# A change to a kernel

A Trainium2 kernel in raw Bass. Each change is traced through the code before it is run; then its result is given, and at the end why.

## The inputs

From the reference program:

~~~python
kernel_name = 'mk_seq_preln_d2_jaxref_r8_13ed7c'
~~~

The reference program's inputs, by name, type and shape:

~~~text
L0_attn_X: float32 [1, 1024, 256]
L0_attn_Wq: float32 [256, 256]
L0_attn_bq: float32 [256]
L0_attn_Wk: float32 [256, 256]
L0_attn_bk: float32 [256]
L0_attn_Wv: float32 [256, 256]
L0_attn_bv: float32 [256]
L0_attn_Wo: float32 [256, 256]
L0_attn_bo: float32 [256]
L0_ffn_gate_weight: float32 [128, 256]
L0_ffn_gate_up_proj: float32 [48, 192, 256]
L0_ffn_down_proj: float32 [48, 256, 96]
L0_ffn_old_to_new: int32 [128]
L1_attn_W_qkvz: float32 [256, 12288]
L1_attn_W_ba: float32 [256, 64]
L1_attn_conv_weight: float32 [8192, 1, 4]
L1_attn_A_log: float32 [32]
L1_attn_dt_bias: float32 [32]
L1_attn_norm_weight: float32 [128]
L1_attn_W_out: float32 [4096, 256]
L1_ffn_Wr: float32 [16, 256]
L1_ffn_bias: float32 [16]
L1_ffn_Wg: float32 [16, 256, 128]
L1_ffn_Wu: float32 [16, 256, 128]
L1_ffn_Wd: float32 [16, 128, 256]
L1_ffn_sWg: float32 [256, 128]
L1_ffn_sWu: float32 [256, 128]
L1_ffn_sWd: float32 [128, 256]
~~~

## The kernel

This version passes the check below. Parts that the changes do not touch are left out, as marked.

~~~python
from contextlib import ExitStack
import concourse.bass as bass
from concourse import mybir
F32 = mybir.dt.float32
BF16 = mybir.dt.bfloat16
I32 = mybir.dt.int32
U32 = mybir.dt.uint32
ALU = mybir.AluOpType
ACT = mybir.ActivationFunctionType
AX = mybir.AxisListType
P = 128
T = 1024
TT = T // P
D = 256
KD = D // P
LN_EPS = 1e-5
H0 = 16
DH = D // H0
SLOTS = ((0, 0), (0, 1), (1, 0), (1, 1), (0, 2), (2, 0), (1, 2))
MAXROW = len(SLOTS) * DH
NEG = -1e30
class Memory:
    def __init__(self, nc, ctx, tag):
        self.nc, self.ctx, self.tag, self.sems = nc, ctx, tag, []
        ctx.callback(self.release)
    def release(self):
        if self.sems:
            self.nc.clear_and_free_semaphores(self.sems)
            self.nc.all_engine_barrier()
    def sb(self, name, shape, dt=F32):
        return self.ctx.enter_context(self.nc.sbuf_tensor(f"{self.tag}_{name}", shape, dt))
    def ps(self, name, shape, dt=F32):
        return self.ctx.enter_context(self.nc.psum_tensor(f"{self.tag}_{name}", shape, dt))
# ... lines 34 to 40 stand in the diff
        block = ctx.enter_context(nc.Block())
# ... lines 42 to 53 stand in the diff
                pool.memset(t[:, :], 0.0).then_inc(filled, 1)
            pool.wait_ge(filled, 4)
            pool.affine_select(out=ident[:, :], in_=ident[:, :], compare_op=ALU.not_equal, fill=1.0,
                               base=0, pattern=[[-1, P]], channel_multiplier=1).then_inc(done, 1)
            pool.affine_select(out=ident_bf[:, :], in_=ident_bf[:, :], compare_op=ALU.not_equal, fill=1.0,
                               base=0, pattern=[[-1, P]], channel_multiplier=1).then_inc(done, 1)
            pool.affine_select(out=neg_upper[:, :], in_=neg_upper[:, :], compare_op=ALU.is_ge, fill=NEG,
                               base=0, pattern=[[-1, P]], channel_multiplier=1).then_inc(done, 1)
# ... lines 62 to 68 stand in the diff
        mv = m.sb("mv", [P, TT, 2])
        var = m.sb("var", [P, TT])
        power = m.sb("power", [P, TT])
        rstd = m.sb("rstd", [P, TT])
        turned = [m.ps(f"turned{i}", [P, 4 * P]) for i in range(4)]
        loaded, power_set, var_done = m.sem("loaded"), m.sem("power_set"), m.sem("var_done")
        stats_done, mv_done = m.sem("stats_done"), m.sem("mv_done")
        rstd_done, xn_done, turn_done, copy_done = (m.sem("rstd_done"), m.sem("xn_done"), m.sem("turn_done"),
                                                    m.sem("copy_done"))
        block = ctx.enter_context(nc.Block())
        if x_dram is not None:
# ... lines 80 to 85 stand in the diff
            pool.wait_ge(power_set, 1)
            pool.wait_ge(var_done, 1)
            pool.tensor_tensor(rstd[:, :], var[:, :], power[:, :], ALU.pow).then_inc(rstd_done, 1)
        @block.vector
        def _(dve):
            if x_dram is not None:
                dve.wait_ge(loaded, 16)
            for t in range(TT):
# ... lines 94 to 98 left out
            dve.tensor_scalar(var[:, :], mv[:, :, 1], LN_EPS, None, ALU.add).then_inc(var_done, 1)
            dve.wait_ge(rstd_done, 1)
            for t in range(TT):
                dve.tensor_scalar(xn[:, t, :], x[:, t, :], mv[:, t, 0:1], rstd[:, t:t + 1],
                                  ALU.subtract, ALU.mult).then_inc(xn_done, 1)
            for k in range(KD):
                dve.wait_ge(turn_done, 2 * k + 2)
                dve.tensor_copy(xn_t[:, k, 4 * P:8 * P], turned[2 * k + 1][:, :]).then_inc(copy_done, 1)
        @block.scalar
        def _(act):
            for k in range(KD):
                act.wait_ge(turn_done, 2 * k + 1)
                act.copy(xn_t[:, k, 0:4 * P], turned[2 * k][:, :]).then_inc(copy_done, 1)
        @block.tensor
        def _(pe):
            for k in range(KD):
                for half in range(2):
                    for j in range(4):
                        t = 4 * half + j
                        if k == 0:
                            pe.wait_ge(xn_done, t + 1)
# ... lines 120 to 148 stand in the diff
        rest = [scratch.sb(f"rest{i}", [P, T]) for i in range(2)]
        rest2 = scratch.sb("rest2", [P, T])
        half_bias = scratch.sb("half_bias", [P, 2, KD])
# ... lines 152 to 238 stand in the diff
            for u, (n, mt) in enumerate(UNITS):
# ... lines 240 to 259 stand in the diff
                    dve.wait_ge(split_s, 3 * u)
                dve.tensor_tensor(rest2[:, :], rest[u % 2][:, :], part[u][:, 0, :], ALU.subtract).then_inc(split_s, 1)
                dve.wait_ge(split_s, 3 * u + 1)
# ... lines 263 to 346 stand in the diff
                    mm.then_inc(st_mm, 1)
            def values(g, i):
                c, k, q0 = steps[i]
# ... lines 350 to 448 stand in the diff
INTER = 96
CAP = 96
SLOT_COUNT = EK * CAP
SHIFT = 14
FAR = 1 << 20
PAIR = 2
def router0_phase(nc, xn, xn_t, ident_bf, slot_far, slot_near, weight, gate_t, old_to_new, xb_dram,
                  cleared):
    with ExitStack() as ctx:
        m = Memory(nc, ctx, "r0")
# ... lines 459 to 466 left out
        before = m.sb("before", [P, P], BF16)
# ... lines 468 to 502 left out
        loaded, made, lg_mm, v, exp_s = m.sem("loaded"), m.sem("made"), m.sem("lg_mm"), m.sem("v"), m.sem("exp_s")
        chosen_s, turned_s, turned_c, count_mm = m.sem("chosen_s"), m.sem("turned_s"), m.sem("turned_c"), m.sem("count_mm")
        total_s, pos_mm, slots_s, sent, neg_s = (m.sem("total_s"), m.sem("pos_mm"), m.sem("slots_s"), m.sem("sent"),
                                                 m.sem("neg_s"))
        block = ctx.enter_context(nc.Block())
        @block.sync
        def _(sp):
            sp.dma_start(gate_sb[:, :, :], gate_t.rearrange("(k p) e -> p k e", p=P)).then_inc(loaded, 16)
            sp.dma_start(map_int[:, :], old_to_new.partition_broadcast(P)).then_inc(loaded, 16)
            sp.dma_start(map_col_int[:, :], old_to_new.rearrange("(p a) -> p a", a=1)).then_inc(loaded, 16)
        @block.gpsimd
        def _(pool):
# ... lines 515 to 519 left out
            pool.wait_ge(cleared, 16)
# ... lines 521 to 529 left out
        def _(pe):
            pe.wait_ge(loaded, 48)
# ... lines 532 to 536 left out
            for t in range(TT):
                pe.wait_ge(chosen_s, t + 1)
                pe.transpose(tr_ps[:, t, :], chosen[:, t, :], ident_bf[:, :]).then_inc(turned_s, 1)
            for t in range(TT):
                pe.wait_ge(turned_c, t + 1)
                pe.matmul(ct_ps[t // 4][:, t % 4, :], chosen_t[:, t, :], same[:, :], start=True, stop=True,
                          skip_group_check=True).then_inc(count_mm, 1)
            for t in range(TT):
                pe.wait_ge(total_s, t + 1)
                mm = pe.matmul(ps_ps[t // 4][:, t % 4, :], before[:, :], count[:, t, :], start=True, stop=(t == 0),
                               skip_group_check=True)
                if t:
                    mm = pe.matmul(ps_ps[t // 4][:, t % 4, :], ones[:, :], total[:, t - 1, :], start=False, stop=True,
                                   skip_group_check=True)
                mm.then_inc(pos_mm, 1)
        @block.scalar
        def _(act):
            for t in range(TT):
                act.wait_ge(neg_s, t + 1)
                act.activation(prob[:, t, :], logit[:, t, :], ACT.Exp, bias=neg_top[:, t:t + 1]).then_inc(exp_s, 1)
            for t in range(TT):
                act.wait_ge(turned_s, TT)
                act.copy(chosen_t[:, t, :], tr_ps[:, t, :]).then_inc(turned_c, 1)
# ... lines 560 to 631 left out
def experts0_phase(nc, ident, gu_t, down_t, xb_dram, y_dram):
    with ExitStack() as ctx:
        m = Memory(nc, ctx, "e0")
        NB = 8
# ... lines 636 to 645 left out
        loaded = [m.sem(f"loaded{i}") for i in range(NB)]
        stored = [m.sem(f"stored{i}") for i in range(NB)]
        xt_mm, xt_c, gu_mm, silu_s, h_s, y_mm, y_c = (m.sem("xt_mm"), m.sem("xt_c"), m.sem("gu_mm"), m.sem("silu_s"),
                                                      m.sem("h_s"), m.sem("y_mm"), m.sem("y_c"))
        block = ctx.enter_context(nc.Block())
# ... lines 651 to 670 left out
            def turn(g, j):
                n = g * NB + j
                pe.wait_ge(loaded[j], g * 48 + 48)
                pe.wait_ge(xt_c, n)
                for k in range(KD):
                    mm = pe.transpose(xt_ps[j % 2][:, k, :], xe[j][:, k * P:(k + 1) * P], ident[0:CAP, 0:CAP])
                mm.then_inc(xt_mm, 1)
# ... lines 678 to 758 left out
def combine0_phase(nc, x, slot_near, weight, y_dram):
    with ExitStack() as ctx:
        m = Memory(nc, ctx, "c0")
        NB = 16
        rows = m.sb("rows", [P, NB, D])
        got = [m.sem(f"got{i}") for i in range(NB)]
        used = m.sem("used")
        block = ctx.enter_context(nc.Block())
        @block.gpsimd
        def _(pool):
            for n in range(TT * TOPK):
                if n >= NB:
                    pool.wait_ge(used, n - NB + 1)
                pool.indirect_dma_start(rows[:, n % NB, :], None, y_dram,
                                        bass.IndirectOffsetOnAxis(ap=slot_near[:, n:n + 1], axis=0)).then_inc(got[n % NB], 16)
        @block.vector
        def _(dve):
            for n in range(TT * TOPK):
                t = n // TOPK
                dve.wait_ge(got[n % NB], 16 * (n // NB + 1))
                if n:
                    dve.wait_ge(used, n)
                dve.scalar_tensor_tensor(x[:, t, :], rows[:, n % NB, :], weight[:, n:n + 1], x[:, t, :],
                                         ALU.mult, ALU.add).then_inc(used, 1)
HK = 16
GR = 2
# ... lines 785 to 790 left out
C_G, C_EDGE, C_BETA, C_IN, C_BIN, C_OUT = range(NCOL)
# ... lines 792 to 803 left out
        loaded, mm_s, act_s, v, rows_s, turned, kept, keep_s = (m.sem("loaded"), m.sem("mm_s"), m.sem("act_s"), m.sem("v"),
                                                                m.sem("rows_s"), m.sem("turned"), m.sem("kept"),
                                                                m.sem("keep_s"))
        ready, clipped = m.sem("ready"), m.sem("clipped")
        block = ctx.enter_context(nc.Block())
# ... lines 809 to 825 left out
        def _(pool):
            pool.memset(flat("keep"), 1.0).then_inc(keep_s, 1)
            pool.wait_ge(keep_s, 1)
            pool.memset(q["keep"][:, :].rearrange("h (c i) -> h c i", i=CH)[:, :, 0:1], 0.0).then_inc(keep_s, 1)
            pool.wait_ge(keep_s, 2)
# ... lines 831 to 910 left out
        zero = m.sb("zero", [P, TT * P])
        s, zeroed, cleared = m.sem("s"), m.sem("zeroed"), m.sem("cleared")
        block = ctx.enter_context(nc.Block())
        @block.vector
        def _(dve):
            dve.memset(zero[:, :], 0.0).then_inc(zeroed, 1)
        @block.sync
        def _(sp):
            sp.wait_ge(zeroed, 1)
            for h in range(GR):
                sp.dma_start(blank_dram[h * TT:(h + 1) * TT].rearrange("t p n -> p t n"),
                             zero[:, :].rearrange("p (t n) -> p t n", n=P)).then_inc(cleared, 16)
            sp.wait_ge(cleared, 16 * GR)
# ... lines 924 to 950 left out
BL = 16
# ... lines 952 to 974 left out
def delta1_phase(nc, x, xn, xn_t, ident, w_qkvz, conv_w, norm_w, w_out, cols, gamma, rows_dram, kk_mask, level_masks,
                 eye_block, block_dram, solved_dram):
    with ExitStack() as ctx:
# ... lines 978 to 995 left out
        L = m.sb("L", [P, GR, TT, P])
        LT = [m.sb(f"LT{i}", [P, GR, TT, P]) for i in range(2)]
        A = [m.sb(f"A{i}", [P, GR, TT, P]) for i in range(2)]
        X = m.sb("X", [P, GR, TT, P])
# ... lines 1000 to 1017 left out
        big = [m.ps(f"big{i}", [P, 2, 512]) for i in range(4)]
        bank = [big[i // 2][:, i % 2, :] for i in range(8)]
        w_in = [m.sem(f"w_in{i}") for i in range(2)]
# ... lines 1021 to 1025 left out
        block = ctx.enter_context(nc.Block())
# ... lines 1027 to 1091 left out
            def turn(g, par):
                sp.wait_ge(s["out_mm"], g * 4 + 1)
                sp.dma_start(wo_sb[:, :, :], w_out[bass.ds(g * GR * DK, GR * DK), :].rearrange("(h p) n -> p h n", p=DK)
                             ).then_inc(s["wo_in"], 16)
# ... lines 1096 to 1409 left out
            def turn(g, par):
                for n in range(NB4):
                    act.wait_ge(s["turn_t"], g * NB4 + n + 1)
                    act.copy(quad(Y, n), bank[2 + n].rearrange("p (t n) -> p t n", n=P)).then_inc(s["turn_s"], 1)
# ... lines 1414 to 1456 left out
        def _(pool):
# ... lines 1458 to 1511 left out
            def gate(g, t):
# ... lines 1513 to 1516 left out
                part = y[:, t, :, :].rearrange("p h e -> p (h e)")
                pool.tensor_tensor(part, part, zs[:, t, :], ALU.mult).then_inc(s["yg_s"], 1)
                pool.wait_ge(s["yg_s"], n + 1)
            def norm(g, par, b):
                at = slice(4 * GR * b, 4 * GR * (b + 1))
# ... lines 1522 to 1532 left out
def router1_phase(nc, xn_t, weight, wr_t, bias):
    with ExitStack() as ctx:
# ... lines 1535 to 1548 left out
        loaded, made, lg_mm, neg_s, exp_s, v = (m.sem("loaded"), m.sem("made"), m.sem("lg_mm"), m.sem("neg_s"),
                                                m.sem("exp_s"), m.sem("v"))
        block = ctx.enter_context(nc.Block())
        @block.sync
        def _(sp):
            sp.dma_start(gate_sb[:, :, :], wr_t.rearrange("(k p) e -> p k e", p=P)).then_inc(loaded, 16)
            sp.dma_start(bias_row[:, :], bias.partition_broadcast(P)).then_inc(loaded, 16)
        @block.gpsimd
        def _(pool):
            pool.iota(iota_i[:, :], [[1, E1]], base=0, channel_multiplier=0).then_inc(made, 1)
        @block.tensor
        def _(pe):
            pe.wait_ge(loaded, 32)
            for t in range(TT):
                for k in range(KD):
                    mm = pe.matmul(lg_ps[:, t, :], xn_t[:, k, t * P:(t + 1) * P], gate_sb[:, k, :],
                                   start=(k == 0), stop=(k == KD - 1), skip_group_check=True)
            mm.then_inc(lg_mm, 1)
        @block.scalar
        def _(act):
            for t in range(TT):
                act.wait_ge(neg_s, 1)
                act.activation(prob[:, t, :], logit[:, t, :], ACT.Exp, bias=neg_top[:, t:t + 1],
                               accum_out=total[:, t:t + 1]).then_inc(exp_s, 1)
# ... lines 1573 to 1604 left out
def experts1_phase(nc, x, xn_t, weight, wg, wu, wd, swg, swu, swd):
    with ExitStack() as ctx:
# ... lines 1607 to 1613 left out
        loaded = [m.sem(f"loaded{i}") for i in range(2)]
        gu_mm, silu_s, h_s, y_mm, x_s = m.sem("gu_mm"), m.sem("silu_s"), m.sem("h_s"), m.sem("y_mm"), m.sem("x_s")
        block = ctx.enter_context(nc.Block())
# ... lines 1617 to 1622 left out
        def _(sp):
            def body(e, par):
                sp.wait_ge(y_mm, e * 4 + 4)
                shared = isinstance(e, int)
                for n, w in enumerate((swg, swu) if shared else (wg, wu)):
                    src = w if shared else w[bass.ds(e, 1), :, :].rearrange("a d i -> (a d) i")
                    sp.dma_start(up_w[par][:, n, :, :], src.rearrange("(k p) i -> p k i", p=P)).then_inc(loaded[par], 16)
                sp.dma_start(dn_w[par][:, :], swd if shared else wd[bass.ds(e, 1), :, :].rearrange("a i d -> (a i) d")
                             ).then_inc(loaded[par], 16)
            loop(sp, body)
        @block.tensor
        def _(pe):
            pe.sem_inc(y_mm, 8)
            pe.wait_ge(x_s, 1)
            pe.wait_ge(h_s, 1)
            def body(e, par):
                pe.wait_ge(loaded[par], e * 24 - 24 * par + 48)
# ... lines 1640 to 1647 left out
                for i in range(4):
# ... lines 1649 to 1651 left out
                    for r in range(2):
                        off = (2 * (i % 2) + r) * P
                        mm = pe.matmul(y_ps[i][:, r, :], h[:, par, i // 2, off:off + P], dn_w[par][:, :],
                                       start=True, stop=True, skip_group_check=True)
                    mm.then_inc(y_mm, 1)
            loop(pe, body)
        @block.scalar
        def _(act):
            def body(e, par):
                for c in range(2):
                    act.wait_ge(gu_mm, e * 2 + c + 1)
                    act.wait_ge(h_s, e * 2 + 1)
                    act.activation(act_g[:, c, :], gu_ps[c][:, 0, :], ACT.Silu).then_inc(silu_s, 1)
            loop(act, body)
        @block.vector
        def _(dve):
            dve.sem_inc(h_s, 1)
            dve.sem_inc(x_s, 1)
            def body(e, par):
# ... lines 1671 to 1673 left out
                for i in range(4):
                    dve.wait_ge(y_mm, e * 4 + i + 9)
                    for r in range(2):
                        t = 2 * i + r
                        ins = dve.scalar_tensor_tensor(x[:, t, :], y_ps[i][:, r, :], weight[:, t, bass.ds(e, 1)] if not
                                                       isinstance(e, int) else weight[:, t, e:e + 1], x[:, t, :],
                                                       ALU.mult, ALU.add)
                    ins.then_inc(x_s, 1)
            loop(dve, body)
def store_phase(nc, x, out):
    with ExitStack() as ctx:
        m = Memory(nc, ctx, "store")
        stored = m.sem("stored")
        block = ctx.enter_context(nc.Block())
        @block.sync
        def _(sp):
            sp.dma_start(out, x[:, :, :]).then_inc(stored, 16)
            sp.wait_ge(stored, 16)
def build(nc, a, out):
    with ExitStack() as ctx:
        m = Memory(nc, ctx, "all")
        x = m.sb("x", [P, TT, D])
        xn = m.sb("xn", [P, TT, D])
        xn_t = m.sb("xn_t", [P, KD, T])
        ident = m.sb("ident", [P, P])
        with ExitStack() as layer:
            l0 = Memory(nc, layer, "l0")
            ident_bf = l0.sb("ident_bf", [P, P], BF16)
            neg_upper = l0.sb("neg_upper", [P, P], BF16)
# ... lines 1703 to 1716 stand in the diff
            layernorm_phase(nc, "ln1", x, xn, xn_t, ident)
            router0_phase(nc, xn, xn_t, ident_bf, slot_far, slot_near, weight, a['L0_ffn_gate_weight'],
                          a['L0_ffn_old_to_new'], xb_dram, cleared)
            experts0_phase(nc, ident, a['L0_ffn_gate_up_proj'], a['L0_ffn_down_proj'], xb_dram, y_dram)
            combine0_phase(nc, x, slot_near, weight, y_dram)
        layernorm_phase(nc, "ln2", x, xn, xn_t, ident)
        with ExitStack() as layer:
            d = Memory(nc, layer, "l1")
# ... lines 1725 to 1729 left out
            block_dram = nc.dram_tensor("blocks_scratch", [NBLK, GR * TT, BL, BL], F32, kind="Internal").ap()
            solved_dram = nc.dram_tensor("solved_scratch", [GR * TT, P, P], F32, kind="Internal").ap()
            rows_dram = nc.dram_tensor("decay_rows_scratch", [2, HV, T], F32, kind="Internal").ap()
            gamma_dram = nc.dram_tensor("decay_tiles_scratch", [HV, TT], F32, kind="Internal").ap()
            gates1_phase(nc, xn_t, ident, a['L1_attn_W_ba'], a['L1_attn_A_log'], a['L1_attn_dt_bias'], cols, gamma,
# ... lines 1735 to 1773 left out
~~~

## The check

Each version is built for the chip and then run in the instruction-level simulator with its race detector on. The run must end, and the outputs must be finite and agree with the reference within bounds. A version can fail by a data race, a semaphore race, a deadlock, NaN or inf, wrong values, a read of memory that it has not written, or a refusal by the build. The simulator fills memory that was never written with NaN and refuses most reads of bytes that still belong to an earlier tile. The race detector takes semaphore waits and drains, with what follows from them, as order. Queue order serves between TensorE's matmuls and transposes, except in the row-tile case below; on another engine it does not order a compute instruction's write after an earlier compute instruction's read, whatever the distance. It also counts as data races, when nothing orders them, two engines on one PSUM bank and 32-partition quadrant, reads included; two matmuls from different row tiles of one tiling mode into one bank and quadrant; and two Pool instructions in which different Q7 cores both read or both write the same 16 partitions, the cores being counted from each operand's start partition. A wait on an engine's compute instruction covers its earlier compute instructions. Most reads of SBUF or PSUM bytes last written under another tensor's name are refused, padding included.

## Change 1, to the kernel above

~~~diff
--- before.py
+++ after.py
@@ -34,7 +34,7 @@
     def sem(self, name):
         self.sems.append(self.nc.alloc_semaphore(f"{self.tag}_{name}"))
         return self.sems[-1]
-def constants_phase(nc, ident, ident_bf, neg_upper, neg_lower, zero, xb_dram, cleared):
+def constants_phase(nc, ident, ident_bf, neg_upper, neg_lower, zero):
     with ExitStack() as ctx:
         m = Memory(nc, ctx, "const")
         filled, done, zeroed = m.sem("filled"), m.sem("done"), m.sem("zeroed")
@@ -42,12 +42,7 @@
         @block.vector
         def _(dve):
             dve.memset(zero[:, :], 0.0).then_inc(zeroed, 1)
-        @block.sync
-        def _(sp):
-            sp.wait_ge(zeroed, 1)
-            rows = xb_dram.rearrange("(p s) d -> p s d", p=P)
-            n = SLOT_COUNT // P
-            sp.dma_start(rows, zero[:, :].unsqueeze(1).broadcast_to([P, n, D])).then_inc(cleared, 16)
+            dve.wait_ge(zeroed, 1)
         @block.gpsimd
         def _(pool):
             for t in (ident, ident_bf, neg_upper, neg_lower):
@@ -62,7 +57,7 @@
             pool.affine_select(out=neg_lower[:, :], in_=neg_lower[:, :], compare_op=ALU.is_ge, fill=NEG,
                                base=0, pattern=[[1, P]], channel_multiplier=-1).then_inc(done, 1)
             pool.wait_ge(done, 4)
-def layernorm_phase(nc, tag, x, xn, xn_t, ident, x_dram=None):
+def layernorm_phase(nc, tag, x, xn, xn_t, ident, x_dram=None, behind=None):
     with ExitStack() as ctx:
         m = Memory(nc, ctx, tag)
         stats = m.sb("stats", [P, TT, 6])
@@ -80,6 +75,8 @@
             @block.sync
             def _(sp):
                 sp.dma_start(x[:, :, :], x_dram).then_inc(loaded, 16)
+                sp.wait_ge(loaded, 16)
+                behind(sp)
         @block.gpsimd
         def _(pool):
             pool.memset(power[:, :], -0.5).then_inc(power_set, 1)
@@ -120,29 +117,29 @@
                         mm = pe.transpose(turned[2 * k + half][:, j * P:(j + 1) * P],
                                           xn[:, t, k * P:(k + 1) * P], ident[:, :])
                     mm.then_inc(turn_done, 1)
-def attention0_phase(nc, x, xn, xn_t, ident, ident_bf, neg_upper, neg_lower, Wq, bq, Wk, bk, Wv, bv, Wo, bo,
-                     parts_dram):
+def attention0_phase(nc, x, xn, xn_t, ident, ident_bf, neg_upper, neg_lower, w_t, qk_bias, v_bias, o_bias, w_in, bias_in):
     with ExitStack() as ctx:
         m = Memory(nc, ctx, "a0")
-        NW = 4
-        w_t = m.sb("w_t", [P, NW, KD, D])
-        qk_bias = m.sb("qk_bias", [P, 2, KD])
-        v_bias = m.sb("v_bias", [P, D])
-        o_bias = m.sb("o_bias", [P, D])
         q_rows = m.sb("q_rows", [P, H0, T], BF16)
         k_rows = m.sb("k_rows", [P, H0, T], BF16)
         v_aug = m.sb("v_aug", [P, TT, H0, 32])
         neg_max = m.sb("neg_max", [P, H0, TT])
         max_rest = m.sb("max_rest", [P, 2, P])
-        max_part = m.sb("max_part", [P, 3, P], BF16)
+        max_part = m.sb("max_part", [P, 2, 3, P], BF16)
+        HALF = H0 // 2
+        HROW = HALF * TT
         big = [m.ps(f"big{i}", [P, 2, 512]) for i in range(4)]
         bank = [big[i // 2][:, i % 2, :] for i in range(8)]
-        w_in, bias_in, bias_half = m.sem("w_in"), m.sem("bias_in"), m.sem("bias_half")
-        qk_mm, first_s, split_s = m.sem("qk_mm"), m.sem("first_s"), m.sem("split_s")
-        ones_set, zero_set, sel_zero, sel_set = m.sem("ones_set"), m.sem("zero_set"), m.sem("sel_zero"), m.sem("sel_set")
+        bias_half, qk_mm, first_s, split_s = m.sem("bias_half"), m.sem("qk_mm"), m.sem("first_s"), m.sem("split_s")
+        ones_set, sel_zero, sel_set = m.sem("ones_set"), m.sem("sel_zero"), m.sem("sel_set")
         v_mm, v_out, turn_mm, rows_s = m.sem("v_mm"), m.sem("v_out"), m.sem("turn_mm"), m.sem("rows_s")
-        s_mm, s_max, max_turned, maxp, max_in = (m.sem("s_mm"), m.sem("s_max"), m.sem("max_turned"), m.sem("maxp"),
-                                                 m.sem("max_in"))
+        s_mm, s_max, max_turned, maxp = m.sem("s_mm"), m.sem("s_max"), m.sem("max_turned"), m.sem("maxp")
+        max_in = [m.sem(f"max_in{b}") for b in range(2)]
+        def send_maxima(sp, b):
+            sp.wait_ge(maxp, 4 * b + 4)
+            for j in range(3):
+                sp.dma_start(q_rows[MAXROW + j:MAXROW + j + 1, b * HALF:(b + 1) * HALF, :]
+                             .rearrange("a h (t q) -> a (h t) q", q=P), max_part[0:HROW, b, j, :]).then_inc(max_in[b], 16)
         blk_setup = ctx.enter_context(ExitStack())
         scratch = Memory(nc, blk_setup, "a0s")
         part = [scratch.sb(f"part{i}", [P, 3, T], BF16) for i in range(2 * KD)]
@@ -152,87 +149,94 @@
         select = scratch.sb("select", [P, 2, 8, 3, MAXROW], BF16)
         block = blk_setup.enter_context(nc.Block())
         UNITS = [(n, mt) for mt in range(KD) for n in range(2)]
+        unit_ps = [big[2], big[3], big[0], big[1]]
         @block.sync
         def _(sp):
-            for n, w in enumerate((Wq, Wk, Wv, Wo)):
-                sp.dma_start(w_t[:, n, :, :], w.rearrange("(k p) o -> p k o", p=P)).then_inc(w_in, 16)
-            sp.dma_start(qk_bias[:, 0, :], bq.rearrange("(m p) -> p m", p=P),
-                         allow_slow_non_contiguous=True).then_inc(bias_in, 16)
-            sp.dma_start(qk_bias[:, 1, :], bk.rearrange("(m p) -> p m", p=P),
-                         allow_slow_non_contiguous=True).then_inc(bias_in, 16)
-            sp.dma_start(v_bias[:, :], bv.partition_broadcast(P)).then_inc(bias_in, 16)
-            sp.dma_start(o_bias[:, :], bo.partition_broadcast(P)).then_inc(bias_in, 16)
+            send_maxima(sp, 0)
         @block.gpsimd
         def _(pool):
             pool.memset(select[:, :, :, :, :].rearrange("p n h j r -> p (n h j r)"), 0.0).then_inc(sel_zero, 1)
-            pool.memset(v_aug[:, :, :, DH:32], 1.0).then_inc(ones_set, 1)
             pool.wait_ge(sel_zero, 1)
             for n in range(2):
                 for r, slot in enumerate(SLOTS):
                     pool.tensor_copy(select[:, n, :, slot[n], r * DH:(r + 1) * DH],
                                      ident_bf[:, :].rearrange("p (h d) -> p h d", d=DH)).then_inc(sel_set, 1)
             pool.wait_ge(sel_set, 2 * len(SLOTS))
-            pool.memset(k_rows[96:P, :, :], 1.0).then_inc(ones_set, 1)
-            pool.wait_ge(ones_set, 2)
+            for i in range(4):
+                pool.memset(k_rows[96:P, 4 * i:4 * i + 4, :], 1.0).then_inc(ones_set, 1)
+            pool.wait_ge(ones_set, 4)
+            pool.memset(v_aug[:, :, :, DH:32], 1.0).then_inc(ones_set, 1)
+            pool.wait_ge(ones_set, 5)
         @block.tensor
         def _(pe):
-            pe.wait_ge(w_in, 16 * NW)
             for u, (n, mt) in enumerate(UNITS):
-                if u >= 2:
-                    pe.wait_ge(first_s, 2 * u - 2)
+                pe.wait_ge(w_in[n], 16)
                 for c in range(2):
                     for k in range(KD):
-                        mm = pe.matmul(big[2 + u % 2][:, c, :], w_t[:, n, k, mt * P:(mt + 1) * P],
+                        mm = pe.matmul(unit_ps[u][:, c, :], w_t[:, n, k, mt * P:(mt + 1) * P],
                                        xn_t[:, k, c * 512:(c + 1) * 512], start=(k == 0), stop=(k == KD - 1))
                 mm.then_inc(qk_mm, 1)
-            for t in range(TT):
-                if t >= 2:
-                    pe.wait_ge(v_out, t - 1)
+            def turn(h, n):
+                u = h // 8 * 2 + n
+                if h % 8 == 0:
+                    pe.wait_ge(split_s, 3 * u + 3)
+                if h == 0:
+                    pe.wait_ge(first_s, 2 * (2 + n) + 2)
+                    pe.wait_ge(sel_set, 2 * len(SLOTS))
+                else:
+                    pe.wait_ge(rows_s, 2 * h - 1 + n)
+                if n == 0 and 1 < h < TT + 2:
+                    pe.wait_ge(v_out, h - 1)
+                if n == 0 and h == HALF + 2:
+                    pe.wait_ge(maxp, 4)
+                for c in range(2):
+                    for j in range(3):
+                        mm = pe.matmul(big[n][0:MAXROW, c, :], select[:, n, h % 8, j, :],
+                                       part[u][:, j, c * 512:(c + 1) * 512], start=(j == 0), stop=(j == 2))
+                mm.then_inc(turn_mm, 1)
+            def scores(h, q):
+                i = h * TT + q
+                if q == 0:
+                    pe.wait_ge(rows_s, 2 * h + 2)
+                if i >= 2:
+                    pe.wait_ge(s_max, i - 1)
+                else:
+                    pe.wait_ge(first_s, 2 * i + 2)
+                width = (q + 1) * P
+                buf = big[2 + q % 2]
+                for c in range((width + 511) // 512):
+                    n = min(512, width - 512 * c)
+                    last = c == (width - 1) // 512
+                    pe.matmul(buf[:, c, 0:n], q_rows[0:MAXROW, h, q * P:(q + 1) * P], k_rows[0:MAXROW, h, c * 512:c * 512 + n],
+                              start=True, stop=not last, skip_group_check=True)
+                    if last:
+                        mm = pe.matmul(buf[:, c, n - P:n], ident_bf[:, :], neg_upper[:, :],
+                                       start=False, stop=True, skip_group_check=True)
+                mm.then_inc(s_mm, 1)
+            def values_of(t):
+                pe.wait_ge(w_in[2], 16)
+                pe.wait_ge(rows_s, 2 * t + 3)
                 for k in range(KD):
-                    mm = pe.matmul(bank[t % 2][:, 0:D], xn_t[:, k, t * P:(t + 1) * P], w_t[:, 2, k, :],
+                    mm = pe.matmul(bank[0][:, 0:D], xn_t[:, k, t * P:(t + 1) * P], w_t[:, 2, k, :],
                                    start=(k == 0), stop=(k == KD - 1))
                 mm.then_inc(v_mm, 1)
-            def turn(h):
-                for n in range(2):
-                    u = h // 8 * 2 + n
-                    if h % 8 == 0:
-                        pe.wait_ge(split_s, 3 * u + 3)
-                    if h == 0 and n == 0:
-                        pe.wait_ge(v_out, TT)
-                        pe.wait_ge(sel_set, 2 * len(SLOTS))
-                    if h:
-                        pe.wait_ge(rows_s, 2 * h - 1 + n)
-                    for c in range(2):
-                        for j in range(3):
-                            mm = pe.matmul(big[n][0:MAXROW, c, :], select[:, n, h % 8, j, :],
-                                           part[u][:, j, c * 512:(c + 1) * 512], start=(j == 0), stop=(j == 2))
-                    mm.then_inc(turn_mm, 1)
-            def scores(h):
-                pe.wait_ge(rows_s, 2 * h + 2)
-                if h == 0:
-                    pe.wait_ge(first_s, 4 * KD)
+            def turn_maxima(b):
+                pe.wait_ge(s_max, (b + 1) * HROW)
+                pe.wait_ge(rows_s, min(2 * ((b + 1) * HALF + 1) + 1, 2 * H0))
+                pe.transpose(bank[0][0:HROW, 0:P], neg_max[:, b * HALF:(b + 1) * HALF, :].rearrange("p h t -> p (h t)"),
+                             ident[:, :]).then_inc(max_turned, 1)
+            turn(0, 0)
+            turn(0, 1)
+            for h in range(H0):
                 for q in range(TT):
-                    i = h * TT + q
-                    if i >= 2:
-                        pe.wait_ge(s_max, i - 1)
-                    width = (q + 1) * P
-                    buf = big[2 + q % 2]
-                    for c in range((width + 511) // 512):
-                        n = min(512, width - 512 * c)
-                        last = c == (width - 1) // 512
-                        pe.matmul(buf[:, c, 0:n], q_rows[:, h, q * P:(q + 1) * P], k_rows[:, h, c * 512:c * 512 + n],
-                                  start=True, stop=not last, skip_group_check=True)
-                        if last:
-                            mm = pe.matmul(buf[:, c, n - P:n], ident_bf[:, :], neg_upper[:, :],
-                                           start=False, stop=True, skip_group_check=True)
-                    mm.then_inc(s_mm, 1)
-            turn(0)
-            for h in range(H0):
-                if h + 1 < H0:
-                    turn(h + 1)
-                scores(h)
-            pe.wait_ge(s_max, H0 * TT)
-            pe.transpose(bank[6][:, 0:P], neg_max[:, :, :].rearrange("p h t -> p (h t)"), ident[:, :]).then_inc(max_turned, 1)
+                    scores(h, q)
+                    if h + 1 < H0 and q in (2, 5):
+                        turn(h + 1, q // 3)
+                if h < TT:
+                    values_of(h)
+                if h == HALF:
+                    turn_maxima(0)
+            turn_maxima(1)
         @block.scalar
         def _(act):
             act.wait_ge(bias_half, 1)
@@ -240,20 +244,19 @@
                 act.wait_ge(qk_mm, u + 1)
                 if u >= 2:
                     act.wait_ge(split_s, 3 * u - 5)
-                flat = big[2 + u % 2][:, :, :].rearrange("p c n -> p (c n)")
+                flat = unit_ps[u][:, :, :].rearrange("p c n -> p (c n)")
                 act.activation(part[u][:, 0, :], flat, ACT.Identity, bias=half_bias[:, n, mt:mt + 1], scale=0.5).then_inc(first_s, 1)
                 act.activation(rest[u % 2][:, :], flat, ACT.Identity, bias=half_bias[:, n, mt:mt + 1], scale=0.5).then_inc(first_s, 1)
-            act.wait_ge(zero_set, 1)
-            act.wait_ge(ones_set, 2)
             for h in range(H0):
                 for n, rows in enumerate((q_rows, k_rows)):
                     act.wait_ge(turn_mm, 2 * h + n + 1)
+                    if n == 1 and h % 4 == 0:
+                        act.wait_ge(ones_set, h // 4 + 1)
                     act.copy(rows[0:MAXROW, h, :], big[n][0:MAXROW, :, :].rearrange("p c n -> p (c n)")).then_inc(rows_s, 1)
         @block.vector
         def _(dve):
             dve.wait_ge(bias_in, 64)
             dve.tensor_scalar(half_bias[:, :, :], qk_bias[:, :, :], 0.5, None, ALU.mult).then_inc(bias_half, 1)
-            dve.memset(q_rows[96:P, :, :], 0.0).then_inc(zero_set, 1)
             def split(u):
                 dve.wait_ge(first_s, 2 * u + 2)
                 if u:
@@ -263,84 +266,82 @@
                 dve.tensor_copy(part[u][:, 1, :], rest2[:, :]).then_inc(split_s, 1)
                 dve.wait_ge(split_s, 3 * u + 2)
                 dve.tensor_tensor(part[u][:, 2, :], rest2[:, :], part[u][:, 1, :], ALU.subtract).then_inc(split_s, 1)
-            def maxima(h):
+            def maxima(h, q):
+                dve.wait_ge(s_mm, h * TT + q + 1)
+                dve.tensor_reduce(neg_max[:, h, q:q + 1], big[2 + q % 2][:, :, :].rearrange("p c n -> p (c n)")[:, 0:(q + 1) * P],
+                                  AX.X, ALU.max, negate=True).then_inc(s_max, 1)
+            def values_of(t):
+                dve.wait_ge(v_mm, t + 1)
+                dve.tensor_tensor(v_aug[:, t, :, 0:DH], bank[0][:, 0:D].rearrange("p (h d) -> p h d", d=DH),
+                                  v_bias[:, :].rearrange("p (h d) -> p h d", d=DH), ALU.add).then_inc(v_out, 1)
+            def split_maxima(b):
+                dve.wait_ge(max_turned, b + 1)
+                if b:
+                    dve.wait_ge(maxp, 4)
+                turned = bank[0][0:HROW, 0:P]
+                dve.tensor_copy(max_part[0:HROW, b, 0, :], turned).then_inc(maxp, 1)
+                dve.wait_ge(maxp, 4 * b + 1)
+                dve.tensor_tensor(max_rest[0:HROW, 0, :], turned, max_part[0:HROW, b, 0, :], ALU.subtract).then_inc(maxp, 1)
+                dve.wait_ge(maxp, 4 * b + 2)
+                dve.tensor_copy(max_part[0:HROW, b, 1, :], max_rest[0:HROW, 0, :]).then_inc(maxp, 1)
+                dve.wait_ge(maxp, 4 * b + 3)
+                dve.tensor_tensor(max_part[0:HROW, b, 2, :], max_rest[0:HROW, 0, :], max_part[0:HROW, b, 1, :], ALU.subtract
+                                  ).then_inc(maxp, 1)
+            for u in range(2 * KD):
+                split(u)
+            for h in range(H0):
                 for q in range(TT):
-                    dve.wait_ge(s_mm, h * TT + q + 1)
-                    dve.tensor_reduce(neg_max[:, h, q:q + 1], big[2 + q % 2][:, :, :].rearrange("p c n -> p (c n)")[:, 0:(q + 1) * P],
-                                      AX.X, ALU.max, negate=True).then_inc(s_max, 1)
-            split(0)
-            split(1)
-            for t in range(TT):
-                dve.wait_ge(v_mm, t + 1)
-                dve.tensor_tensor(v_aug[:, t, :, 0:DH], bank[t % 2][:, 0:D].rearrange("p (h d) -> p h d", d=DH),
-                                  v_bias[:, :].rearrange("p (h d) -> p h d", d=DH), ALU.add).then_inc(v_out, 1)
-            split(2)
-            split(3)
-            for h in range(H0):
-                maxima(h)
-            dve.wait_ge(max_turned, 1)
-            dve.tensor_copy(max_part[:, 0, :], bank[6][:, 0:P]).then_inc(maxp, 1)
-            dve.wait_ge(maxp, 1)
-            dve.tensor_tensor(max_rest[:, 0, :], bank[6][:, 0:P], max_part[:, 0, :], ALU.subtract).then_inc(maxp, 1)
-            dve.wait_ge(maxp, 2)
-            dve.tensor_copy(max_part[:, 1, :], max_rest[:, 0, :]).then_inc(maxp, 1)
-            dve.wait_ge(maxp, 3)
-            dve.tensor_tensor(max_part[:, 2, :], max_rest[:, 0, :], max_part[:, 1, :], ALU.subtract).then_inc(maxp, 1)
+                    maxima(h, q)
+                    if q == 0 and 0 < h <= TT:
+                        values_of(h - 1)
+                    if q == 0 and h == HALF + 1:
+                        split_maxima(0)
+            split_maxima(1)
         blk_setup.close()
-        blk_max = ctx.enter_context(ExitStack())
-        block = blk_max.enter_context(nc.Block())
-        @block.sync
-        def _(sp):
-            sp.wait_ge(maxp, 4)
-            for j in range(3):
-                sp.dma_start(parts_dram[0, 0, j * H0:(j + 1) * H0, :].rearrange("h (t q) -> (h t) q", q=P),
-                             max_part[:, j, :]).then_inc(max_in, 16)
-            sp.wait_ge(max_in, 48)
-            sp.dma_start(q_rows[MAXROW:MAXROW + 3, :, :],
-                         parts_dram[0, 0, 0:3 * H0, :].rearrange("(j h) t -> j h t", j=3)).then_inc(max_in, 16)
-            sp.wait_ge(max_in, 64)
-        blk_max.close()
         v_quad = m.sb("v_quad", [P, 2, TT, 4, 32])
         NPB = 8
         probs = m.sb("probs", [P, NPB, 512])
         o_t = m.sb("o_t", [P, 2, 512])
-        o_all = m.sb("o_all", [P, TT, H0, 32])
-        rden = m.sb("rden", [P, TT, H0])
+        rden = m.sb("rden", [P, 2, 4, 4])
         o_tok, o_feat = xn, xn_t
         QUADS = H0 // 4
         steps = [(c, k, max(c * 512, k * P)) for c in range(2) for k in range(4 * c + 4)]
+        NS = len(steps)
         NST = 6
-        PER = 4 * len(steps)
+        PER = 4 * NS
         st_mm, exp_done, pv_done, vq_set = m.sem("st_mm"), m.sem("exp_done"), m.sem("pv_done"), m.sem("vq_set")
-        o_copied, o_turned, o_kept = m.sem("o_copied"), m.sem("o_turned"), m.sem("o_kept")
-        blk_pv = ctx.enter_context(ExitStack())
-        block = blk_pv.enter_context(nc.Block())
+        o_copied, o_turned, rd, o_kept = m.sem("o_copied"), m.sem("o_turned"), m.sem("rd"), m.sem("o_kept")
+        b_added, of_t, of_c, y_mm, y_out = m.sem("b_added"), m.sem("of_t"), m.sem("of_c"), m.sem("y_mm"), m.sem("y_out")
+        block = ctx.enter_context(nc.Block())
         first_k = {c: next(i for i, s in enumerate(steps) if s[0] == c) for c in range(2)}
         last_k = {c: max(i for i, s in enumerate(steps) if s[0] == c) for c in range(2)}
+        @block.sync
+        def _(sp):
+            send_maxima(sp, 1)
+            sp.wait_ge(max_in[1], 48)
         @block.gpsimd
         def _(pool):
-            with pool.Fori(0, QUADS) as g:
-                pool.wait_ge(pv_done, g * PER + 1)
+            for g in range(QUADS):
+                if g >= 2:
+                    pool.wait_ge(pv_done, (g - 1) * PER)
                 for j in range(4):
-                    ins = pool.tensor_copy(v_quad[:, 0, :, j, :],
-                                           v_aug[:, :, bass.ds(g * 4 + j, 1), :].rearrange("p t a d -> p t (a d)"))
-                    ins.then_inc(vq_set, 1)
+                    pool.tensor_copy(v_quad[:, g % 2, :, j, :], v_aug[:, :, g * 4 + j, :]).then_inc(vq_set, 1)
         @block.tensor
         def _(pe):
             def scores(g, i):
                 c, k, q0 = steps[i]
+                if i == 0 and g % 2 == 0:
+                    pe.wait_ge(max_in[g // 2], 48)
                 for j in range(4):
-                    n = 4 * i + j
+                    n = g * PER + 4 * i + j
                     buf = bank[n % NST]
                     if n >= NST:
-                        pe.wait_ge(exp_done, g * PER + n - NST + 2)
-                    else:
-                        pe.wait_ge(exp_done, g * PER + 1)
+                        pe.wait_ge(exp_done, n - NST + 1)
                     off = q0 - c * 512
                     diag = q0 == k * P
-                    lhs = k_rows[:, bass.ds(g * 4 + j, 1), k * P:(k + 1) * P].rearrange("p a t -> p (a t)")
-                    rhs = q_rows[:, bass.ds(g * 4 + j, 1), q0:(c + 1) * 512].rearrange("p a t -> p (a t)")
-                    mm = pe.matmul(buf[:, off:512], lhs, rhs, start=True, stop=not diag, skip_group_check=True)
+                    mm = pe.matmul(buf[:, off:512], k_rows[0:MAXROW + 3, g * 4 + j, k * P:(k + 1) * P],
+                                   q_rows[0:MAXROW + 3, g * 4 + j, q0:(c + 1) * 512], start=True, stop=not diag,
+                                   skip_group_check=True)
                     if diag:
                         mm = pe.matmul(buf[:, off:off + P], ident_bf[:, :], neg_lower[:, :], start=False, stop=True,
                                        skip_group_check=True)
@@ -350,99 +351,88 @@
                 off = q0 - c * 512
                 if i == 0:
                     pe.wait_ge(vq_set, g * 4 + 4)
-                if i == first_k[c]:
-                    pe.wait_ge(o_copied, g * 2 + c + 1)
+                if i == first_k[c] and g * 2 + c:
+                    pe.wait_ge(o_copied, g * 2 + c)
                 for j in range(4):
-                    n = 4 * i + j
-                    pe.wait_ge(exp_done, g * PER + n + 2)
-                    mm = pe.matmul(bank[6][32 * j:32 * j + 32, off:512], v_quad[:, 0, k, j, :],
+                    n = g * PER + 4 * i + j
+                    pe.wait_ge(exp_done, n + 1)
+                    mm = pe.matmul(bank[6][32 * j:32 * j + 32, off:512], v_quad[:, g % 2, k, j, :],
                                    probs[:, n % NPB, off:512], start=(i == first_k[c]), stop=(i == last_k[c]),
                                    skip_group_check=True)
                     mm.then_inc(pv_done, 1)
             def turn(g, c):
-                pe.wait_ge(o_copied, g * 2 + c + 2)
-                pe.wait_ge(o_kept, g * 2 + c + 1)
+                pe.wait_ge(o_copied, g * 2 + c + 1)
+                if g * 2 + c:
+                    pe.wait_ge(o_kept, g * 2 + c)
                 for r in range(4):
                     mm = pe.transpose(bank[7][:, r * P:(r + 1) * P], o_t[:, c, r * P:(r + 1) * P], ident[:, :])
                 mm.then_inc(o_turned, 1)
-            pe.sem_inc(pv_done, 1)
-            pe.sem_inc(o_turned, 1)
-            with pe.Fori(0, QUADS) as g:
-                scores(g, 0)
-                for i in range(len(steps)):
-                    if i + 1 < len(steps):
-                        scores(g, i + 1)
-                    values(g, i)
-                    if i == first_k[1] + 1:
-                        turn(g, 0)
-                turn(g, 1)
-        @block.scalar
-        def _(act):
-            act.sem_inc(exp_done, 1)
-            with act.Fori(0, QUADS) as g:
-                for i, (c, k, q0) in enumerate(steps):
-                    off = q0 - c * 512
-                    for j in range(4):
-                        n = 4 * i + j
-                        act.wait_ge(st_mm, g * PER + n + 1)
-                        if n >= NPB:
-                            act.wait_ge(pv_done, g * PER + n - NPB + 2)
-                        else:
-                            act.wait_ge(pv_done, g * PER + 1)
-                        act.activation(probs[:, n % NPB, off:512], bank[n % NST][:, off:512], ACT.Exp).then_inc(exp_done, 1)
-        @block.vector
-        def _(dve):
-            dve.sem_inc(o_copied, 1)
-            dve.sem_inc(o_kept, 1)
-            with dve.Fori(0, QUADS) as g:
-                for c in range(2):
-                    dve.wait_ge(pv_done, g * PER + 4 * last_k[c] + 5)
-                    dve.wait_ge(o_turned, g * 2 + c + 1)
-                    dve.tensor_copy(o_t[:, c, :], bank[6]).then_inc(o_copied, 1)
-                    dve.wait_ge(o_turned, g * 2 + c + 2)
-                    for r in range(4):
-                        ins = dve.tensor_copy(o_all[:, 4 * c + r, bass.ds(g * 4, 4), :].rearrange("p h d -> p (h d)"),
-                                        bank[7][:, r * P:(r + 1) * P])
-                    ins.then_inc(o_kept, 1)
-        blk_pv.close()
-        rd, ot, of_t, of_c, y_mm, y_out = (m.sem("rd"), m.sem("ot"), m.sem("of_t"), m.sem("of_c"), m.sem("y_mm"),
-                                           m.sem("y_out"))
-        block = ctx.enter_context(nc.Block())
-        @block.vector
-        def _(dve):
-            dve.reciprocal(rden[:, :, :], o_all[:, :, :, DH]).then_inc(rd, 1)
-            dve.wait_ge(rd, 1)
-            for t in range(TT):
-                dve.tensor_tensor(o_tok[:, t, :].rearrange("p (h d) -> p h d", d=DH), o_all[:, t, :, 0:DH],
-                                  rden[:, t, :].unsqueeze(2).broadcast_to([P, H0, DH]), ALU.mult).then_inc(ot, 1)
-            for t in range(TT):
-                dve.tensor_tensor(x[:, t, :], x[:, t, :], o_bias[:, :], ALU.add).then_inc(rd, 1)
-            for t in range(TT):
-                dve.wait_ge(y_mm, t + 1)
-                dve.wait_ge(rd, TT + 1)
-                dve.tensor_tensor(x[:, t, :], x[:, t, :], bank[4 + t % 2][:, 0:D], ALU.add).then_inc(y_out, 1)
-        @block.scalar
-        def _(act):
-            for n in range(4):
-                act.wait_ge(of_t, n + 1)
-                act.copy(o_feat[:, n // 2, (n % 2) * 512:(n % 2 + 1) * 512], bank[n]).then_inc(of_c, 1)
-        @block.tensor
-        def _(pe):
+            order = [(g, i) for g in range(QUADS) for i in range(NS)]
+            scores(0, 0)
+            for at, (g, i) in enumerate(order):
+                if at + 1 < len(order):
+                    scores(*order[at + 1])
+                values(g, i)
+                if i == first_k[1] + 1:
+                    turn(g, 0)
+                if i == 1 and g:
+                    turn(g - 1, 1)
+            turn(QUADS - 1, 1)
+            pe.wait_ge(exp_done, QUADS * PER)
             for n in range(4):
                 k, half = n // 2, n % 2
+                pe.wait_ge(o_kept, 2 * QUADS - 1 + half)
                 for j in range(4):
                     t = 4 * half + j
-                    pe.wait_ge(ot, t + 1)
                     mm = pe.transpose(bank[n][:, j * P:(j + 1) * P], o_tok[:, t, k * P:(k + 1) * P], ident[:, :])
                 mm.then_inc(of_t, 1)
-            pe.wait_ge(of_c, 4)
-            for t in range(TT):
+            pe.wait_ge(w_in[3], 16)
+            for t in range(TT):
+                if t % 4 == 0:
+                    pe.wait_ge(of_c, 3 + t // 4)
                 if t >= 2:
                     pe.wait_ge(y_out, t - 1)
                 for k in range(KD):
                     mm = pe.matmul(bank[4 + t % 2][:, 0:D], o_feat[:, k, t * P:(t + 1) * P], w_t[:, 3, k, :],
                                    start=(k == 0), stop=(k == KD - 1))
                 mm.then_inc(y_mm, 1)
+        @block.scalar
+        def _(act):
+            for g in range(QUADS):
+                for i, (c, k, q0) in enumerate(steps):
+                    off = q0 - c * 512
+                    for j in range(4):
+                        n = g * PER + 4 * i + j
+                        act.wait_ge(st_mm, n + 1)
+                        if n >= NPB:
+                            act.wait_ge(pv_done, n - NPB + 1)
+                        act.activation(probs[:, n % NPB, off:512], bank[n % NST][:, off:512], ACT.Exp).then_inc(exp_done, 1)
+            for n in range(4):
+                act.wait_ge(of_t, n + 1)
+                act.copy(o_feat[:, n // 2, (n % 2) * 512:(n % 2 + 1) * 512], bank[n]).then_inc(of_c, 1)
+        @block.vector
+        def _(dve):
+            for t in range(TT):
+                dve.tensor_tensor(x[:, t, :], x[:, t, :], o_bias[:, :], ALU.add).then_inc(b_added, 1)
+            for g in range(QUADS):
+                for c in range(2):
+                    dve.wait_ge(pv_done, g * PER + 4 * last_k[c] + 4)
+                    if g:
+                        dve.wait_ge(o_turned, g * 2 + c - 1)
+                    dve.tensor_copy(o_t[:, c, :], bank[6]).then_inc(o_copied, 1)
+                    dve.wait_ge(o_turned, g * 2 + c + 1)
+                    turned = bank[7].rearrange("p (r h d) -> p r h d", r=4, d=32)
+                    dve.reciprocal(rden[:, c, :, :], turned[:, :, :, DH]).then_inc(rd, 1)
+                    dve.wait_ge(rd, g * 2 + c + 1)
+                    for r in range(4):
+                        own = o_tok[:, 4 * c + r, g * 4 * DH:(g + 1) * 4 * DH].rearrange("p (h d) -> p h d", d=DH)
+                        ins = dve.tensor_tensor(own, turned[:, r, :, 0:DH], rden[:, c, r, :].unsqueeze(2).broadcast_to([P, 4, DH]),
+                                                ALU.mult)
+                    ins.then_inc(o_kept, 1)
+            dve.wait_ge(b_added, TT)
+            for t in range(TT):
+                dve.wait_ge(y_mm, t + 1)
+                dve.tensor_tensor(x[:, t, :], x[:, t, :], bank[4 + t % 2][:, 0:D], ALU.add).then_inc(y_out, 1)
 NE = 128
 EK = 48
 TOPK = 8
@@ -1703,14 +1693,34 @@
             neg_lower = l0.sb("neg_lower", [P, P], BF16)
             zero = l0.sb("zero", [P, D])
             cleared = l0.sem("cleared")
-            parts_dram = nc.dram_tensor("parts_scratch", [2 * KD, 3, P, T], BF16, kind="Internal").ap()
             xb_dram = nc.dram_tensor("slots_scratch", [SLOT_COUNT, D], F32, kind="Internal").ap()
             y_dram = nc.dram_tensor("expert_out_scratch", [SLOT_COUNT, D], F32, kind="Internal").ap()
-            constants_phase(nc, ident, ident_bf, neg_upper, neg_lower, zero, xb_dram, cleared)
-            layernorm_phase(nc, "ln0", x, xn, xn_t, ident, a['L0_attn_X'].rearrange("b (t p) d -> p (b t) d", p=P))
-            attention0_phase(nc, x, xn, xn_t, ident, ident_bf, neg_upper, neg_lower,
-                             *(a[f'L0_attn_{n}'] for n in ('Wq', 'bq', 'Wk', 'bk', 'Wv', 'bv', 'Wo', 'bo')),
-                             parts_dram)
+            constants_phase(nc, ident, ident_bf, neg_upper, neg_lower, zero)
+            att = layer.enter_context(ExitStack())
+            aw = Memory(nc, att, "aw")
+            w_t = aw.sb("w_t", [P, 4, KD, D])
+            qk_bias = aw.sb("qk_bias", [P, 2, KD])
+            v_bias = aw.sb("v_bias", [P, D])
+            o_bias = aw.sb("o_bias", [P, D])
+            w_in = [aw.sem(f"w_in{i}") for i in range(4)]
+            bias_in = aw.sem("bias_in")
+            def behind_x(sp):
+                def weight_in(n, name):
+                    sp.dma_start(w_t[:, n, :, :], a[f"L0_attn_{name}"].rearrange("(k p) o -> p k o", p=P)).then_inc(w_in[n], 16)
+                weight_in(0, "Wq")
+                weight_in(1, "Wk")
+                for i, name in enumerate(("bq", "bk")):
+                    sp.dma_start(qk_bias[:, i, :], a[f"L0_attn_{name}"].rearrange("(m p) -> p m", p=P),
+                                 allow_slow_non_contiguous=True).then_inc(bias_in, 16)
+                weight_in(2, "Wv")
+                weight_in(3, "Wo")
+                for tile, name in ((v_bias, "bv"), (o_bias, "bo")):
+                    sp.dma_start(tile[:, :], a[f"L0_attn_{name}"].partition_broadcast(P)).then_inc(bias_in, 16)
+                sp.dma_start(xb_dram.rearrange("(p s) d -> p s d", p=P),
+                             zero[:, :].unsqueeze(1).broadcast_to([P, SLOT_COUNT // P, D])).then_inc(cleared, 16)
+            layernorm_phase(nc, "ln0", x, xn, xn_t, ident, a['L0_attn_X'].rearrange("b (t p) d -> p (b t) d", p=P), behind_x)
+            attention0_phase(nc, x, xn, xn_t, ident, ident_bf, neg_upper, neg_lower, w_t, qk_bias, v_bias, o_bias, w_in, bias_in)
+            att.close()
             slot_far = l0.sb("slot_far", [P, TT * TOPK], I32)
             slot_near = l0.sb("slot_near", [P, TT * TOPK], I32)
             weight = l0.sb("weight", [P, TT * TOPK])
~~~

### Trace

**1. Hunks in order.**
- `constants_phase`: the SP DMA into `xb_dram` goes; `dve.wait_ge(zeroed, 1)` comes.
- `layernorm_phase`: SP waits `loaded`, then calls `behind(sp)`.
- `attention0_phase` setup: weights and biases come from the caller. `max_part` is `[P, 2, 3, P]`, and `max_in` is two semaphores. `send_maxima` goes SBUF to SBUF. `unit_ps` uses big2, big3, big0, big1. V matmuls move to bank 0 between heads. `k_rows` ones come in four memsets, and the `q_rows` zero memset goes.
- Second block: loops unrolled, `v_quad` double-buffered, normalisation done from bank 7, projection merged in.
- `build`: `aw` tensors and semaphores, `behind_x`, `att.close()`.

**2. Moved loads.** `zero` is written by DVE, which waits `zeroed` before its block ends, so the later SP read follows the block boundary. `cleared` still gets one 16 and the router keeps `pool.wait_ge(cleared, 16)`. `w_in[0..3]` each take one DMA and are waited at 16. `bias_in` takes four and DVE waits 64 before anything reads `qk_bias`, `v_bias` or, in the second block, `o_bias`. The Trainium skill's DMA page says only the full count proves landing; each wait is for a full count. ln1 and ln2 pass no `x_dram`, so `behind=None` is never called. The `aw` tiles outlive ln0, and all their DMAs are waited before `att.close()`. Closed.

**3. Units.** PE writes u=0..3 into big2, big3, big0, big1 with no reuse. ACT reuses `rest[0]` at u=2 after `split_s` ≥ 1 and `rest[1]` at u=3 after ≥ 4, the first reads of splits 0 and 1. `turn(0, 0)` overwrites big0 after `first_s` ≥ 6, and `turn(0, 1)` big1 after 8: exactly ACT's two reads of units 2 and 3. DVE runs all four splits without needing a score, so no cycle arises.

**4. Does bank 0 get two users at once?** For h=0, PE issues scores q=0..2, `turn(1,0)`, up to q=5, `turn(1,1)`, the rest, then `values_of(0)`. That waits `rows_s` ≥ 3, the ACT copy of (1,0). DVE reads it after `maxima(1,0)`. `turn(2,0)`, at h=1, q=2, waits `v_out` ≥ 1. Middle: `values_of(4)` waits 11, which is copy (5,0); `turn(6,0)` waits `v_out` ≥ 5. Last: `values_of(7)` waits 17, copy (8,0); DVE reads it at h=8; `turn(9,0)` waits 8, and 9 < TT+2. After head 8, `turn_maxima(0)` waits `rows_s` ≥ 19, copy (9,0), and `s_max` ≥ 64. DVE splits at h=9, q=0, and `turn(10,0)` waits `maxp` ≥ 4. The final transpose waits `s_max` 128 and `rows_s` min(35,32)=32. ACT, DVE and PE never hold bank 0 together.

**5. Could that order deadlock?** DVE takes `maxima(h,0)` before `values_of(h-1)`; PE issued that V matmul before `scores(h,0)`. PE's `scores(h,2)` needs only `maxima(h,0)`, and the turn behind it needs `v_out` h, DVE's next instruction. At h=9, `max_turned` was issued before `scores(9,0)`. No cycle.

**6. Score buffers.** i=0 waits `first_s` 2 and i=1 waits 4. Later i waits `s_max` ≥ i-1, the reduction of i-2 on the same big tile. i=127 waits 126. Scores read only rows 0:112, which ACT writes for both tensors, so dropping the zero memset leaves no unwritten read here.

**7. Ones rows.** Pool writes `k_rows[96:128]` in head groups 0-3 to 12-15, with counts 1..4. ACT's k copy at h=0,4,8,12 waits 1,2,3,4 before overwriting rows 96..111. The full-partition `v_aug` memset follows `pool.wait_ge(ones_set, 4)`, and the first k memset follows `sel_set` 14, so the change of start partition between Pool operands is waited on. `v_aug` columns 16:32 and DVE's 0:16 are disjoint.

**8. Maxima.** Transposing `[P, 64]` gives bank 0 rows 0..63, ordered (h,t). Parts b=0 end `maxp` at 1..4 and b=1 at 5..8. `max_rest` is rewritten after `maxp` ≥ 5. Each batch sends three DMAs of 64×128 elements into rows 112..114. The destination view is `[1, 64, 128]` against source `[64, 128]`: the element counts and traversal orders agree. Whether the builder compares ranks is not printed, and the Trainium skill does not say. Merging (h t) is regular: h step 1024 equals 8 × 128. PE waits `max_in[0]` 48 at g=0 and `max_in[1]` 48 at g=2, covering heads 0-7 and 8-15. `max_part` belongs to `m`, so closing the scratch leaves it alive under the flying DMA. Scores now read 0:115; rows 112..114 of `k_rows` are Pool's ones.

**9. Probability pipeline.** PER = 48, with `last_k` 3 and 11. n=6 waits `exp_done` 1 and n=191 waits 186. `probs` n=8 waits `pv_done` 1 and n=191 waits 184. PE runs one step of four ahead: n=4i+7 needs exp 4i+1, whose own wait is at most `pv_done` 4i-6. No cycle. `v_quad` half g%2 is rewritten at g=2 after 48 and at g=3 after 96, when quad g-2 ended. All of the `v_quad` half that PE reads is written under its name before `vq_set` 4g+4 releases PE.

**10. Banks 6 and 7.** `values` at i=4, g=0 waits `o_copied` 1; g=1, i=0 waits 2; g=3, i=4 waits 7. The first values step covers columns 0:512 in all four quadrants. `turn(g,0)` sits at i=5 and `turn(g-1,1)` at i=1 of the next quad; DVE needs the latter before copying (g,0), and values i=4 comes later in PE order. `turn` waits `o_kept` 2g+c before overwriting bank 7. DVE rewrites `o_t[:, c]` after `o_turned` 2g+c-1, the turn that read it.

**11. Is `rden[:, c]` rewritten after earlier DVE reads with nothing but queue order?** At (g+1,c) DVE waits `o_turned` 2g+c+3. That PE turn waited `o_kept` 2g+c+2, beyond the reads' own increment 2g+c+1. The order is transitive. Read after write is held by `rd` 2g+c+1. Each multiply has one PSUM and one SBUF input, legal by the Trainium skill's PSUM page. Bank columns decompose as r=4, h=4, d=32, with the denominator at column 16, a ones column.

**12. Projection.** PE waits `exp_done` 192 before reusing banks 0..5. Half 0 waits `o_kept` 7, which is (3,0); half 1 waits 8. Matmuls t=0..3 need feature copies n=0 and 2, given by `of_c` ≥ 3; t=4 waits 4. Banks 4 and 5 alternate under `y_out` t-1; t=7 waits 6. DVE's second write to `x` follows `b_added` 8.

**13. Forecast.** No fault was found in the counts, bank ownership or coverage. The riskiest new access is the PE read of `q_rows[0:MAXROW + 3, ...]`, closed by `pe.wait_ge(max_in[g // 2], 48)`. What remains is the builder's handling of the `[1, 64, 128]` DMA view. A pass is expected.

Verdict before the run: it passes the check (chance of passing: 80 in 100).

### Result

The version passed the check.

## Why change 1 passed

A near version failed with a semaphore race:

~~~text
SemaphoreRace: PE (I-1471) waits for semaphore $121 a0_max_in >= 48, which can be met by SP (I-227) (incremented it to 16), SP (I-228) (incremented it to 32), SP (I-229) (incremented it to 48) and also by SP (I-228) (incremented it to 32), SP (I-229) (incremented it to 48), SP (I-1444) (incremented it to 64): on hardware the wait may pass after either.
~~~

From that version to this one:

~~~diff
--- before.py
+++ after.py
@@ -135,10 +135,10 @@
         v_mm, v_out, turn_mm, rows_s = m.sem("v_mm"), m.sem("v_out"), m.sem("turn_mm"), m.sem("rows_s")
         s_mm, s_max, max_turned, maxp = m.sem("s_mm"), m.sem("s_max"), m.sem("max_turned"), m.sem("maxp")
-        max_in = m.sem("max_in")
+        max_in = [m.sem(f"max_in{b}") for b in range(2)]
         def send_maxima(sp, b):
             sp.wait_ge(maxp, 4 * b + 4)
             for j in range(3):
                 sp.dma_start(q_rows[MAXROW + j:MAXROW + j + 1, b * HALF:(b + 1) * HALF, :]
-                             .rearrange("a h (t q) -> a (h t) q", q=P), max_part[0:HROW, b, j, :]).then_inc(max_in, 16)
+                             .rearrange("a h (t q) -> a (h t) q", q=P), max_part[0:HROW, b, j, :]).then_inc(max_in[b], 16)
         blk_setup = ctx.enter_context(ExitStack())
         scratch = Memory(nc, blk_setup, "a0s")
@@ -319,5 +319,5 @@
         def _(sp):
             send_maxima(sp, 1)
-            sp.wait_ge(max_in, 96)
+            sp.wait_ge(max_in[1], 48)
         @block.gpsimd
         def _(pool):
@@ -332,5 +332,5 @@
                 c, k, q0 = steps[i]
                 if i == 0 and g % 2 == 0:
-                    pe.wait_ge(max_in, 48 * (g // 2) + 48)
+                    pe.wait_ge(max_in[g // 2], 48)
                 for j in range(4):
                     n = g * PER + 4 * i + j
~~~

The most fragile place is the in-flight maxima of heads 0-7. `send_maxima(sp, 0)` issues three DMAs in the setup block and nothing there waits for them. `send_maxima(sp, 1)` issues three more in the second block, where PE first needs batch 0.

The near version counted both batches on one `max_in`, and PE waited `48 * (g // 2) + 48`, so 48 at g=0. Its message shows the gap: I-227, I-228 and I-229 meet 48, but so do I-228, I-229 and I-1444. I-1444, the increment to 64, is likely the first DMA of batch 1. On that second path PE could read row 112 of `q_rows` before its DMA had landed. The waits for 96 needed all six DMAs, so they were not ambiguous.

In this version `.then_inc(max_in[b], 16)` gives each batch its own semaphore, and `pe.wait_ge(max_in[g // 2], 48)` can be met only by all three DMAs of that batch. The message supplies the deciding rule: a wait must not be satisfiable by an increment it did not count, unless that increment is ordered after the wait or after the increments that the wait counted. The Trainium skill's DMA page agrees, as it says that the completions of DMAs in flight are not ordered with each other and advises one semaphore per in-flight slot. Whether a chip would take the bad path was not run.

The trace in hindsight. The forecast was right. Step 8 decided it: three DMAs per batch, PE waiting `max_in[0]` 48 at g=0 and `max_in[1]` 48 at g=2. It counted the increments but did not ask whether another batch could meet the same wait, which is what the near version shows. Recounted: `rows_s` 19 is copy (9,0), `o_kept` 7 is quad (3,0), n=191 waits `exp_done` 186 and `pv_done` 184. Step 8 left one guess open, the `[1, 64, 128]` destination against a `[64, 128]` source; the pass settles that the build takes it.

To carry over. When a change leaves one batch of DMAs in flight across a block and sends a second batch later, check that a wait for the first batch's count cannot be filled by the second batch's increments; a semaphore per batch closes it.
